# Split second layer norm of the last batch, router pair weights by sigmoid on ScalarE, and a new order of the first expert's opening work around the router

A Trainium2 kernel in raw Bass, reviewed for correctness before it was run.

## The reference

~~~python
import numpy as np
import jax
import jax.numpy as jnp
def _softmax(x, axis=-1):
    return jax.nn.softmax(x, axis=axis)
def _gelu(x):
    return jax.nn.gelu(x, approximate=True)
def _silu(x):
    return jax.nn.silu(x)
def _sigmoid(x):
    return jax.nn.sigmoid(x)
def _layernorm(x, axis=-1, eps=1e-05):
    m = jnp.mean(x, axis=axis, keepdims=True)
    v = jnp.var(x, axis=axis, keepdims=True)
    return (x - m) / jnp.sqrt(v + eps)
def _scatter_add(tgt, idx, src, axis=0):
    return tgt.at[idx].add(src)
def _segment_sum(src, seg, n):
    return jax.ops.segment_sum(src, seg, n)
kernel_name = 'mk_early_fusion_d1_tok_img1024_r4_f0baee'
def setup_inputs(seed: int=0):
    np.random.seed(seed)
    _w = jnp.asarray
    def _rec_inputs():
        import jax
        import jax.numpy as jnp
        _rk = jax.random.key(seed)
        x = -0.00016672 + 0.999947 * jax.random.normal(jax.random.fold_in(_rk, 1), (4, 3, 96, 96), jnp.float32)
        txt = 0.00222731 + 1.14264 * jax.random.normal(jax.random.fold_in(_rk, 2), (4, 512, 256), jnp.float32)
        return (x, txt)
    x, txt = _rec_inputs()
    def _L0_tok_setup():
        import jax, jax.numpy as jnp
        import numpy as np
        IN_CH, P, EMB, IMG_H, IMG_W = (3, 16, 256, 96, 96)
        N_PATCH = IMG_H // P * (IMG_W // P)
        key = jax.random.key(seed)
        k1, k2, k3, k4, k5 = jax.random.split(key, 5)
        x = jax.random.normal(k1, (64, IN_CH, IMG_H, IMG_W), dtype=jnp.float32)
        W = jax.random.normal(k2, (P * P * IN_CH, EMB), dtype=jnp.float32) * 0.02
        b = jax.random.normal(k3, (EMB,), dtype=jnp.float32) * 0.02
        cls_token = jax.random.normal(k4, (1, 1, EMB), dtype=jnp.float32)
        pos_emb = jax.random.normal(k5, (N_PATCH + 1, EMB), dtype=jnp.float32)
        return {'x': x, 'W': W, 'b': b, 'cls_token': cls_token, 'pos_emb': pos_emb}
    _L0_tok_all = _L0_tok_setup()
    _L0_tok_in = {k: v for k, v in _L0_tok_all.items() if k in ('W', 'b', 'cls_token', 'pos_emb')}
    del _L0_tok_all
    def _L0_attn_setup():
        import math
        import jax, jax.numpy as jnp
        import numpy as np
        B, T, C, H, DQK, DV = (2, 512, 256, 16, 64, 64)
        key = jax.random.key(seed)
        ks = jax.random.split(key, 5)
        x = jax.random.normal(ks[0], (B, T, C), dtype=jnp.float32)
        w_q = jax.random.normal(ks[1], (H, DQK, C), dtype=jnp.float32) / math.sqrt(C)
        w_k = jax.random.normal(ks[2], (H, DQK, C), dtype=jnp.float32) / math.sqrt(C)
        w_v = jax.random.normal(ks[3], (H, DV, C), dtype=jnp.float32) / math.sqrt(C)
        w_o = jax.random.normal(ks[4], (DV * H, C), dtype=jnp.float32) / math.sqrt(C)
        return {'x': x, 'w_q': w_q, 'w_k': w_k, 'w_v': w_v, 'w_o': w_o}
    _L0_attn_all = _L0_attn_setup()
    _L0_attn_in = {k: v for k, v in _L0_attn_all.items() if k in ('w_q', 'w_k', 'w_v', 'w_o')}
    del _L0_attn_all
    def _L0_ffn_setup():
        import jax, jax.numpy as jnp
        import numpy as np
        TOP_K = 2
        key = jax.random.key(seed)
        ks = jax.random.split(key, 5)
        B, T, D, E, F = (2, 512, 256, 8, 512)
        scale_d = 1.0 / np.sqrt(D)
        scale_f = 1.0 / np.sqrt(F)
        return {'x': jax.random.normal(ks[0], (B, T, D), jnp.float32), 'kernel_router_DE': jax.random.normal(ks[1], (D, E), jnp.float32) * scale_d, 'kernel_gating_EDF': jax.random.normal(ks[2], (E, D, F), jnp.float32) * scale_d, 'kernel_up_EDF': jax.random.normal(ks[3], (E, D, F), jnp.float32) * scale_d, 'kernel_down_EFD': jax.random.normal(ks[4], (E, F, D), jnp.float32) * scale_f}
    _L0_ffn_all = _L0_ffn_setup()
    _L0_ffn_in = {k: v for k, v in _L0_ffn_all.items() if k in ('kernel_router_DE', 'kernel_gating_EDF', 'kernel_up_EDF', 'kernel_down_EFD')}
    del _L0_ffn_all
    return {'x': x, 'txt': txt, 'L0_tok_W': _L0_tok_in['W'], 'L0_tok_b': _L0_tok_in['b'], 'L0_tok_cls_token': _L0_tok_in['cls_token'], 'L0_tok_pos_emb': _L0_tok_in['pos_emb'], 'L0_attn_w_q': _L0_attn_in['w_q'], 'L0_attn_w_k': _L0_attn_in['w_k'], 'L0_attn_w_v': _L0_attn_in['w_v'], 'L0_attn_w_o': _L0_attn_in['w_o'], 'L0_ffn_kernel_router_DE': _L0_ffn_in['kernel_router_DE'], 'L0_ffn_kernel_gating_EDF': _L0_ffn_in['kernel_gating_EDF'], 'L0_ffn_kernel_up_EDF': _L0_ffn_in['kernel_up_EDF'], 'L0_ffn_kernel_down_EFD': _L0_ffn_in['kernel_down_EFD']}
def reference(x, txt, L0_tok_W, L0_tok_b, L0_tok_cls_token, L0_tok_pos_emb, L0_attn_w_q, L0_attn_w_k, L0_attn_w_v, L0_attn_w_o, L0_ffn_kernel_router_DE, L0_ffn_kernel_gating_EDF, L0_ffn_kernel_up_EDF, L0_ffn_kernel_down_EFD):
    import jax
    import jax.numpy as jnp
    def _L0_tok_ref(x, W, b, cls_token, pos_emb):
        import jax, jax.numpy as jnp
        import numpy as np
        IN_CH, P, EMB, IMG_H, IMG_W = (3, 16, 256, 96, 96)
        N_PATCH = IMG_H // P * (IMG_W // P)
        B, C, H, Wd = x.shape
        p = P
        xp = x.reshape(B, C, H // p, p, Wd // p, p)
        xp = jnp.transpose(xp, (0, 2, 4, 3, 5, 1)).reshape(B, -1, p * p * C)
        tok = jnp.einsum('bnf,fe->bne', xp, W) + b
        cls = jnp.broadcast_to(cls_token, (B, 1, tok.shape[-1]))
        out = jnp.concatenate([cls, tok], axis=1) + pos_emb
        return out
    def _L0_attn_ref(x, w_q, w_k, w_v, w_o):
        import math
        import jax, jax.numpy as jnp
        import numpy as np
        B, T, C, H, DQK, DV = (2, 512, 256, 16, 64, 64)
        n, t, c = x.shape
        q = jnp.einsum('ntc,hdc->nhtd', x, w_q)
        k = jnp.einsum('ntc,hdc->nhtd', x, w_k)
        v = jnp.einsum('ntc,hdc->nhtd', x, w_v)
        scale = 1.0 / math.sqrt(w_q.shape[1])
        a = jnp.einsum('nhtd,nhsd->nhts', q, k) * scale
        causal = jnp.arange(t)[:, None] < jnp.arange(t)[None, :]
        a = jnp.where(causal[None, None, :, :], -jnp.inf, a)
        a = jax.nn.softmax(a, axis=3)
        y = jnp.einsum('nhts,nhsd->nthd', a, v).reshape(n, t, -1)
        return y @ w_o
    def _L0_ffn_ref(x, kernel_router_DE, kernel_gating_EDF, kernel_up_EDF, kernel_down_EFD):
        import jax, jax.numpy as jnp
        import numpy as np
        TOP_K = 2
        E = kernel_router_DE.shape[-1]
        x = x.astype(jnp.float32)
        router_logits_BTE = jnp.einsum('BTD,DE->BTE', x, kernel_router_DE)
        probs_BTE = jax.nn.softmax(router_logits_BTE.astype(jnp.float32), axis=-1)
        weights_BTX, indices_BTX = jax.lax.top_k(probs_BTE, TOP_K)
        norm_weights_BTX = jax.nn.softmax(weights_BTX, axis=-1)
        one_hot_BTXE = jax.nn.one_hot(indices_BTX, num_classes=E, dtype=jnp.float32)
        full_weights_BTE = jnp.sum(one_hot_BTXE * norm_weights_BTX[..., None], axis=2)
        gating_BTEF = jnp.einsum('BTD,EDF->BTEF', x, kernel_gating_EDF)
        fuse_BTEF = jax.nn.silu(gating_BTEF) * jnp.einsum('BTD,EDF->BTEF', x, kernel_up_EDF)
        down_BTED = jnp.einsum('BTEF,EFD->BTED', fuse_BTEF, kernel_down_EFD)
        out_BTD = jnp.einsum('BTED,BTE->BTD', down_BTED, full_weights_BTE)
        return out_BTD.astype(jnp.float32)
    h = _L0_tok_ref(x, L0_tok_W, L0_tok_b, L0_tok_cls_token, L0_tok_pos_emb)
    h = jnp.concatenate([h, txt], axis=1)
    h = h + _L0_attn_ref(_layernorm(h, axis=-1), L0_attn_w_q, L0_attn_w_k, L0_attn_w_v, L0_attn_w_o)
    h = h + _L0_ffn_ref(_layernorm(h, axis=-1), L0_ffn_kernel_router_DE, L0_ffn_kernel_gating_EDF, L0_ffn_kernel_up_EDF, L0_ffn_kernel_down_EFD)
    return h
_drawn_inputs = setup_inputs
def setup_inputs(seed=0):
    import zlib
    import numpy as np
    out = dict(_drawn_inputs(seed))
    spreads = {}
    factors = {}
    for name, (base, spread) in spreads.items():
        noise = np.random.default_rng([zlib.crc32(name.encode()), seed]).standard_normal(out[name].shape)
        drawn = base * np.exp(spread * noise) if base else spread * noise
        out[name] = jnp.asarray(drawn.astype(out[name].dtype))
    for name, factor in factors.items():
        out[name] = (out[name] * factor).astype(out[name].dtype)
    return out
~~~

## The kernel before

This version passed the check below.

Parts that the change does not touch are left out, as marked.

~~~python
import math
from contextlib import ExitStack
import concourse.bass as bass
from concourse import mybir
F32 = mybir.dt.float32
F32R = mybir.dt.float32r
ALU = mybir.AluOpType
ACT = mybir.ActivationFunctionType
AX = mybir.AxisListType
B, CH, IMG, P = 4, 3, 96, 16
C = 256
CC = C // 128
G = IMG // P
NP = G * G
TXT = 512
T0 = NP + 1
NT = 1 + TXT // 128
T = T0 + TXT
TP = 552
HT = TP // 2
H, D = 16, 64
HD = H * D
NPAIR = H // 2
E, F = 8, 512
FT = F // 128
WE = 2 * CC * F + FT * C
PIECES = [(k, min(k + 512, WE)) for k in range(0, WE, 512)]
LN_EPS = 1e-5
Q_SCALE = -1.0 / D ** 0.5
MASKED = 1e30
SIZE = [T0] + [128] * (NT - 1)
START = [0] + [T0 + 128 * i for i in range(NT - 1)]
SEEN = [START[i] + SIZE[i] for i in range(NT)]
P_AT = [sum(SEEN[:i]) for i in range(NT)]
P_LEN = P_AT[-1] + TP
NTOK = B * T
REST = B * TXT
CHUNKS = [(0, 512), (512, 1024), (1024, 1536), (1536, 1920), (1920, NTOK)]
X_ROWS = 3 * T0
DOWN = [(128 * k, 128) for k in range(B * (NT - 1))] + [(REST, X_ROWS), (REST + X_ROWS, T0)]
ND = len(DOWN)
# ... lines 42 to 44 left out
NTURN = NT
NS = NT * 2
DOWNWARD = tuple(reversed(range(NT)))
BY_DVE = (2, 1)
BY_POOL = [(i, h) for i in DOWNWARD for h in range(2) if (i, h) != BY_DVE]
TURNS = [range(0, 1), range(1, 3), range(3, 5)]
STARTED = [("xT", g) for g in range(len(TURNS))] + [("Q", 0), ("K", 0)] + [("S", 0, i) for i in DOWNWARD]
EARLY = 4
VALUES = [("V", i, half) for i in range(NT) for half in range(2)]
FIRST = STARTED[:len(TURNS) + 2] + [u for k, i in enumerate(DOWNWARD) for u in VALUES[2 * k:2 * k + 2] + [("S", 0, i)]]
ENDED = [("x2T", g) for g in range(len(TURNS))]
# ... lines 56 to 101 left out
def fusion_block_kernel(nc, x, txt, tok_w, tok_b, cls_token, pos_emb, w_q, w_k, w_v, w_o,
                        w_router, w_gate, w_up, w_down, out):
    ctx = ExitStack()
    with ctx:
        def sem(name):
            return ctx.enter_context(nc.semaphore(name))
        def keep(name, shape, dt=F32):
            return ctx.enter_context(nc.sbuf_tensor(name, shape, dt))
# ... lines 110 to 121 left out
        work = ctx.enter_context(nc.psum_tensor("work", [128, 4, 512], F32))
        turned = [ctx.enter_context(nc.psum_tensor(f"turned{h}", [128, 512], F32)) for h in range(2)]
        y_text = ctx.enter_context(nc.psum_tensor("y_text", [128, 512], F32))
        y_first = ctx.enter_context(nc.psum_tensor("y_first", [128, 512], F32))
        banks = [work[:, k, :] for k in range(4)] + [turned[0], turned[1], y_text, y_first]
        def load_expert(sp, e):
# ... lines 128 to 131 left out
            sp.dma_start(wraw[:, 2 * CC * F:].rearrange("p (f d) -> p f d", f=FT),
                         w_down[e].rearrange("(f p) d -> p f d", p=128)).then_inc(we_raw_in, 16)
        def split_upper(act, e, s, k):
            lo, hi = PIECES[k]
            act.wait_ge(we_raw_in, e * 48 + 48)
            nc.scalar.activation(wehi[s][:, lo:hi], wraw[:, lo:hi], ACT.Copy).then_inc(we_hi, 1)
        def split_lower(eng, e, s, k):
            lo, hi = PIECES[k]
            eng.wait_ge(we_hi, e * len(PIECES) + k + 1)
            eng.tensor_tensor(welo[s][:, lo:hi], wraw[:, lo:hi], wehi[s][:, lo:hi].bitcast(F32),
                                    ALU.subtract).then_inc(we_lo, 1)
        with ExitStack() as one:
            def sb(name, shape, dt=F32):
                return one.enter_context(nc.sbuf_tensor(name, shape, dt))
# ... lines 146 to 175 left out
            KP, DX = CH * P, P // 2
            tokw = v[0:2 * KP, :, :].rearrange("p a n -> p (a n)")[:, 0:DX * C].rearrange("p (d e) -> p d e", d=DX)
            COLS = 64 + T0
# ... lines 179 to 209 left out
            def batches(eng, begin, body):
# ... lines 211 to 213 left out
                body(B - 1, frame_of(B - 1, True), True)
            def norm_no(b, which, last=False):
                return 2 * b + (1 if which == 0 or last else 2)
            with nc.Block() as block:
                W_UNITS = [(m, c, half) for m in range(3) for c in range(CC) for half in range(2)]
                @block.sync
                def _(sp):
                    def load_txt(b):
                        sp.dma_start(acc[:, b * (NT - 1):(b + 1) * (NT - 1), :], txt[b].rearrange(
                            "(r p) c -> p r c", p=128)).then_inc(txt_in if b else txt0_in, 16)
                    def load_images(g):
                        for side in range(2):
# ... lines 226 to 263 left out
                def _(pool):
                    nc.gpsimd.memset(ident[:, :], 1.0).then_inc(ident_made, 1)
                    pool.wait_ge(ident_made, 1)
                    nc.gpsimd.affine_select(out=ident[:, :], in_=ident[:, :], pattern=[[-1, 128]],
                                            compare_op=ALU.is_equal, fill=0.0, base=0,
                                            channel_multiplier=1).then_inc(ident_made, 1)
                    nc.gpsimd.memset(minus_half[:, :], -0.5).then_inc(half_made, 1)
                    nc.gpsimd.memset(mask[:, :], 0.0).then_inc(mask_made, 1)
                    pool.wait_ge(mask_made, 1)
                    nc.gpsimd.affine_select(out=mask[:, :], in_=mask[:, :], pattern=[[-1, TP + START[-1]]],
                                            compare_op=ALU.is_ge, fill=MASKED, base=START[-1],
                                            channel_multiplier=1).then_inc(mask_made, 1)
                    pool.wait_ge(half_made, 1)
                    def rstd_of_all(n):
                        pool.wait_ge(eps_done, n + 1)
                        nc.gpsimd.tensor_tensor(rstd[:, :], var_eps[:, :], minus_half[:, :],
                                                ALU.pow).then_inc(rstd_done, 1)
                    def norm(b, p):
                        for k, i in enumerate(DOWNWARD):
                            pool.wait_ge(share_done, (b * NPAIR + p) * NT + k + 1)
                            for h in [h for h in range(2) if (i, h) in BY_POOL]:
                                rows = prob[0:SIZE[i], p % 2, h, P_AT[i]:P_AT[i] + SEEN[i]]
                                nc.gpsimd.tensor_tensor(
                                    rows, rows, share[0:SIZE[i], p % 2, i, h:h + 1].to_broadcast(
                                        [SIZE[i], SEEN[i]]), ALU.mult).then_inc(norm_done, 1)
                    def begin(fr):
                        rstd_of_all(0)
                        norm(0, 0)
                    def body(b, fr, last):
                        for p in range(NPAIR):
                            if p + 1 < NPAIR or not last:
                                norm(b, p + 1)
                            if p == NPAIR - 3 and not last:
                                rstd_of_all(norm_no(b, 0))
                        if last:
                            for k in range(len(PIECES)):
                                split_lower(pool, 0, 0, k)
                        rstd_of_all(norm_no(b, 1, last))
                    batches(pool, begin, body)
                @block.tensor
                def _(pe):
                    def patches(g):
                        pe.wait_ge(px_shifted[g], 16)
                        for d in range(DX):
# ... lines 308 to 329 left out
                    pe.sem_inc(pv_done, 1)
                    def claim(fr, u, after=None):
                        n = max(fr.before[u], fr.freed[after]) if after else fr.before[u]
                        if not (isinstance(fr.free0, int) and fr.free0 + n <= 0):
# ... lines 334 to 501 left out
                @block.scalar
                def _(act):
                    for n, (m, c, half) in enumerate(W_UNITS):
                        act.wait_ge(w_turned, n + 1)
                        nc.scalar.activation(whi[:, m, c, half * 512:(half + 1) * 512], work[:, n % 4, :], ACT.Copy,
                                             scale=Q_SCALE if m == 0 else 1.0).then_inc(w_hi, 1)
                    act.sem_inc(turn_done[0], 1)
                    act.sem_inc(y_done, 1)
                    def upper(fr, u, dst, src):
                        act.wait_ge(unit_ready, fr.is_ready(u))
                        nc.scalar.activation(dst, src, ACT.Copy).then_inc(hi_done, 1)
                    def upper_x(fr, groups=range(len(TURNS))):
# ... lines 514 to 522 left out
                    def expo(fr, p, i):
                        for h in range(2):
                            act.wait_ge(unit_free, fr.is_free(("S", p, i)) - 1 + h)
                            rows = prob[0:SIZE[i], p % 2, h, P_AT[i]:P_AT[i] + SEEN[i]]
                            nc.scalar.activation(rows, rows, ACT.Exp, scale=-1.0, bias=low[0:SIZE[i], p % 2, i, h:h + 1],
                                                 accum_out=total[0:SIZE[i], p % 2, i, h:h + 1]).then_inc(exp_done, 1)
                    def take_turned(b, p, j):
                        at_pair = b * NPAIR + p
                        act.wait_ge(turn_ready[0], at_pair * NTURN + j + 1)
                        act.wait_ge(pv_done, 1 + at_pair * NT + j - 1)
                        w = 512 - (START[max(j, 1)] - T0)
                        nc.scalar.activation(probT[0:SIZE[j], j % 2, 0, 0:w], turned[0][0:SIZE[j], 0:w],
                                             ACT.Copy).then_inc(turn_done[0], 1)
                    def take_first(b, p):
                        act.wait_ge(first0_ready, b * NPAIR + p + 1)
                        nc.scalar.activation(probT0[:, :, :], y_first[0:T0, 128:256].rearrange(
                            "p (h n) -> p h n", h=2)[:, :, 0:T0], ACT.Copy).then_inc(first0_done, 1)
                    def take_y(b, p):
                        act.wait_ge(y_ready, b * NPAIR + p + 1)
                        nc.scalar.activation(yT[:, p, 0:T0], y_first[:, 0:T0], ACT.Copy)
                        nc.scalar.activation(yT[:, p, T0:T], y_text[:, :], ACT.Copy).then_inc(y_done, 1)
                    def upper_wo(n):
                        k = slice(512 * n, 512 * n + 512)
                        act.wait_ge(wo_in, 16)
                        nc.scalar.activation(wohi[:, k], wo_raw[:, k], ACT.Copy).then_inc(wo_hi, 1)
                    def begin(fr):
                        for u in FIRST:
# ... lines 550 to 555 left out
                            elif u[0] != "V":
                                upper_qk(fr, u[0], 0)
                        act.wait_ge(wo_lo, NPAIR * C // 512)
                    def body(b, fr, last):
                        for p in range(NPAIR):
# ... lines 561 to 580 left out
                        take_y(b, NPAIR - 1)
                        act.wait_ge(y_done, 1 + (b + 1) * NPAIR)
                        for i in range(NT):
                            if i >= 2:
                                act.wait_ge(unit_ready, fr.is_ready(("O", i - 2)))
                            nc.scalar.activation(yhi[i % 2][:, :, 0:SIZE[i]], yT[:, :, START[i]:START[i] + SIZE[i]],
                                                 ACT.Copy).then_inc(yhi_done, 1)
# ... lines 588 to 592 left out
                def _(dve):
                    nc.vector.memset(px[:, :, 0:1, :], 0.0).then_inc(px_zero, 1)
                    nc.vector.memset(px[:, :, T0:65, :], 0.0).then_inc(px_zero, 1)
                    for t in (xhi, xlo):
                        nc.vector.memset(t[:, :, T:TP].bitcast(F32), 0.0).then_inc(pads, 1)
                    nc.vector.memset(var_eps[:, :], 1.0).then_inc(pads, 1)
                    def lower_weights(which):
                        for n, (m, c, half) in enumerate(W_UNITS):
# ... lines 601 to 605 left out
                            nc.vector.scalar_tensor_tensor(
                                out=dst, in0=work[:, n % 4, :], scalar=Q_SCALE if m == 0 else 1.0,
                                in1=top, op0=ALU.mult, op1=ALU.subtract).then_inc(w_lo, 1)
                    def add_patches(g):
                        dve.wait_ge(patch_ready, g + 1)
                        for side in range(2):
                            at = 64 * side
                            nc.vector.tensor_tensor(first[:, 2 * g + side, :], turned[g][at:at + T0, 0:C],
                                                    extra[:, 0, :], ALU.add).then_inc(patch_done, 1)
                    dve.sem_inc(unit_free, 1)
                    dve.sem_inc(turn_done[1], 1)
                    def h_tile(b, i):
                        if i == 0:
                            return first[:, bass.ds(b, 1), :].rearrange("p a c -> p (a c)")
                        return acc[:, bass.ds(b * (NT - 1) + (i - 1), 1), :].rearrange("p a c -> p (a c)")
                    def stats_of(b, i):
                        nc.vector.bn_stats(stats[0:SIZE[i], i, :], h_tile(b, i)).then_inc(stats_done, 1)
                    def mean_of_all(n):
                        dve.wait_ge(stats_done, (n + 1) * NT)
                        dve.sem_inc(passed_dve, 1)
                        for i in range(NT):
                            nc.vector.bn_aggr(mean_var[0:SIZE[i], i, :], stats[0:SIZE[i], i, :]).then_inc(aggr_done, 1)
                        dve.wait_ge(aggr_done, (n + 1) * NT)
                        nc.vector.tensor_scalar(var_eps[0:T0, 0:1], mean_var[0:T0, 0, 1:2], LN_EPS, None, ALU.add)
                        nc.vector.tensor_scalar(var_eps[:, 1:NT], mean_var[:, 1:NT, 1], LN_EPS, None,
                                                ALU.add).then_inc(eps_done, 1)
                    def xhat_of_all(b, n):
                        dve.wait_ge(rstd_done, n + 1)
                        for i in range(NT):
                            nc.vector.tensor_scalar(xhat[0:SIZE[i], i, :], h_tile(b, i), mean_var[0:SIZE[i], i, 0:1],
                                                    rstd[0:SIZE[i], i:i + 1], ALU.subtract, ALU.mult
                                                    ).then_inc(xhat_done, 1)
                    def lower(fr, u, dst, src, top):
                        dve.wait_ge(hi_done, fr.is_hi(u))
                        nc.vector.tensor_tensor(dst, src, top, ALU.subtract).then_inc(unit_free, 1)
                    def lower_x(fr, groups=range(len(TURNS))):
                        for g in groups:
# ... lines 643 to 680 left out
                    def norm_one(b, p):
# ... lines 682 to 684 left out
                        nc.vector.tensor_scalar(rows, rows, share[0:SIZE[i], p % 2, i, h:h + 1], None,
                                                ALU.mult).then_inc(norm_dve_done, 1)
                    def take_turned(b, p, j):
                        at_pair = b * NPAIR + p
# ... lines 689 to 693 left out
                    def lower_wo(n):
                        k = slice(512 * n, 512 * n + 512)
                        dve.wait_ge(wo_hi, n + 1)
                        nc.vector.tensor_tensor(wolo[:, k], wo_raw[:, k], wohi[:, k].bitcast(F32),
                                                ALU.subtract).then_inc(wo_lo, 1)
                    def begin(fr):
                        lower_weights(0)
                        dve.wait_ge(extra_in, 48)
                        nc.vector.tensor_tensor(extra[:, 0, :], extra[:, 0, :], extra[:, 1, :], ALU.add).then_inc(extra_done, 1)
                        dve.wait_ge(extra_done, 1)
                        dve.wait_ge(txt0_in, 16)
                        for i in range(1, NT):
                            stats_of(0, i)
                        add_patches(0)
                        dve.wait_ge(patch_done, 2)
                        stats_of(0, 0)
                        dve.wait_ge(pads, 3)
                        mean_of_all(0)
                        lower_weights(1)
                        xhat_of_all(0, 0)
                        lower_weights(2)
                        for u in FIRST:
                            if u[0] == "xT":
                                lower_x(fr, [u[1]])
                                if u[1] == len(TURNS) - 1:
                                    add_patches(1)
                            elif u[0] == "V":
                                take_values(fr, [u])
                            elif u[0] == "S":
                                i = u[2]
                                if i == NT - 1:
# ... lines 725 to 737 left out
                    def body(b, fr, last):
                        for p in range(NPAIR):
# ... lines 740 to 743 left out
                            take_turned(b, p, 0)
                            if more and nxt == 0:
                                lower_qk(fr, "Q", nxt)
                            if more:
                                lower_qk(fr, "K", nxt)
                            take_turned(b, p, 1)
                            if p < NT and not last:
                                stats_of(b + 1, p)
                            if p == NPAIR - 3 and not last:
                                mean_of_all(norm_no(b, 0))
                            if p == NPAIR - 2 and not last:
                                xhat_of_all(b + 1, norm_no(b, 0))
                            for j in range(NT):
                                if more:
                                    masked(fr, nxt, NT - 1 - j)
                                if j + 2 < NT:
                                    take_turned(b, p, j + 2)
                                if more and j + 3 < NT:
                                    shares(b, p + 1, NT - 1 - j)
                            if more:
# ... lines 764 to 770 left out
                        def lower_y(i):
                            dve.wait_ge(yhi_done, b * NT + i + 1)
                            nc.vector.tensor_tensor(ylo[i % 2][:, :, 0:SIZE[i]], yT[:, :, START[i]:START[i] + SIZE[i]],
                                                    yhi[i % 2][:, :, 0:SIZE[i]].bitcast(F32), ALU.subtract
                                                    ).then_inc(ylo_done, 1)
                        lower_y(0)
                        if not last:
                            take_values(fr, VALUES[:2])
                        lower_y(1)
                        if not last:
                            take_values(fr, VALUES[2:EARLY])
                        for i in range(NT):
                            u = ("O", i)
                            dve.wait_ge(unit_ready, fr.is_ready(u))
                            nc.vector.tensor_tensor(h_tile(b, i), work[0:SIZE[i], fr.banks[u][0], 0:C], h_tile(b, i),
                                                    ALU.add).then_inc(unit_free, 1)
                            dve.wait_ge(unit_free, fr.is_free(u))
                            dve.sem_inc(passed_dve, 1)
                            stats_of(b, i)
                            if i + 2 < NT:
                                lower_y(i + 2)
                        n = norm_no(b, 1, last)
                        mean_of_all(n)
                        if not last:
                            take_values(fr, VALUES[EARLY:EARLY + 2])
                        xhat_of_all(b, n)
                        if not last:
                            take_values(fr, VALUES[EARLY + 2:])
                        for g in range(len(TURNS)):
                            u = ("x2T", g)
                            lo, hi = turned_tokens(g)
                            dve.wait_ge(unit_ready, fr.is_ready(u))
# ... lines 803 to 809 left out
        with ExitStack() as two:
            def sb(name, shape, dt=F32):
                return two.enter_context(nc.sbuf_tensor(name, shape, dt))
# ... lines 813 to 818 left out
            mixed = sb("mixed", [128, 2, C])
            logitT = sb("logitT", [E, NTOK])
            logit = sb("logit", [128, ND, E])
            pr = sb("pr", [128, ND, E])
            eq = sb("eq", [128, ND, E])
            ahead = sb("ahead", [128, E])
            euler = sb("euler", [128, ND])
            one_hot = sb("one_hot", [128, 2, ND, E])
            gatew = sb("gatew", [128, ND, E])
            wcol = sb("wcol", [128, 2, ND])
            r1 = sb("r1", [128, 8, ND])
            moved = sem("moved")
            x2_hi, x2_lo = sem("x2_hi"), sem("x2_lo")
            l_ready, l_done, l_zero, lt_ready, lt_done = (
                sem(n) for n in ("l_ready", "l_done", "l_zero", "lt_ready", "lt_done"))
            step = sem("step")
            ahead_made, x2_lo_rest = sem("ahead_made"), sem("x2_lo_rest")
            power_asked, power_given = sem("power_asked"), sem("power_given")
            exp_asked, exp_given = sem("exp_asked"), sem("exp_given")
            gu_ready, silu_done, fuse_done, fhi_done, flo_done = (
                sem(n) for n in ("gu_ready", "silu_done", "fuse_done", "fhi_done", "flo_done"))
            down_ready, down_done = sem("down_ready"), sem("down_done")
            wcol_done, stored = sem("wcol_done"), sem("stored")
            NC = len(CHUNKS)
            GU_AHEAD, DOWN_AHEAD = 1, 4
            NG = NC * FT
            SPLITS = [(c, lo, hi) for lo, hi in CHUNKS for c in range(CC)]
# ... lines 846 to 850 left out
            with nc.Block() as block:
# ... lines 852 to 888 left out
                STEPS = [(c + 1, c) for c in range(NC - 1)] + [(NC, NC - 1)]
                @block.gpsimd
                def _(pool):
                    nc.gpsimd.memset(logit[:, :, :], 0.0).then_inc(l_zero, 1)
                    for k in range(E):
                        nc.gpsimd.memset(ahead[:, k:k + 1], float(E - k)).then_inc(ahead_made, 1)
                    nc.gpsimd.memset(euler[:, :], math.e).then_inc(ahead_made, 1)
                    for n in range(CC, len(SPLITS)):
                        c, lo, hi = SPLITS[n]
                        pool.wait_ge(x2_hi, n + 1)
                        nc.gpsimd.tensor_tensor(x2lo[:, c, lo:hi], x2T[:, c, lo:hi], x2hi[:, c, lo:hi].bitcast(F32),
                                                ALU.subtract).then_inc(x2_lo_rest, 1)
                    pool.wait_ge(ahead_made, E + 1)
                    pool.wait_ge(power_asked, 1)
                    nc.gpsimd.tensor_tensor(r1[:, 3, :], euler[:, :], r1[:, 2, :], ALU.pow).then_inc(power_given, 1)
                @block.tensor
                def _(pe):
                    pe.sem_inc(down_ready, 1)
                    def logits(n):
                        lo, hi = CHUNKS[n]
                        if n >= 2:
# ... lines 910 to 914 left out
                    def gate_up(e, s, c, f):
                        lo, hi = CHUNKS[c]
                        bank = 2 * ((c * FT + f) % 2)
                        if not (isinstance(e, int) and e == 0 and c * FT + f == 0):
                            pe.wait_ge(fuse_done, GU_AHEAD + e * NG + c * FT + f - 1)
                        for w, what in enumerate(("gate", "up")):
                            dst = work[:, bank + w, 0:hi - lo]
# ... lines 922 to 928 left out
                    def down(e, s, c, t):
# ... lines 930 to 932 left out
                        if t == 0:
                            pe.wait_ge(flo_done, e * NG + (c + 1) * FT)
                        pe.wait_ge(down_done, DOWN_AHEAD + e * ND + n - 3)
                        dst = dbanks[(s * ND + n) % 4][0:rows, 0:C]
                        for f in range(FT):
# ... lines 938 to 978 left out
                def _(act):
                    def upper_x2(n):
                        c, lo, hi = SPLITS[n]
                        nc.scalar.activation(x2hi[:, c, lo:hi], x2T[:, c, lo:hi], ACT.Copy).then_inc(x2_hi, 1)
                    def gate(e, s, c, f):
                        n = c * FT + f
                        w = CHUNKS[c][1] - CHUNKS[c][0]
                        act.wait_ge(gu_ready, e * NG + n + 1)
                        nc.scalar.activation(silu[:, n % 2, 0:w], work[:, 2 * (n % 2), 0:w],
                                             ACT.Silu).then_inc(silu_done, 1)
                    def upper(e, s, c, f):
                        n = c * FT + f
                        w = CHUNKS[c][1] - CHUNKS[c][0]
                        act.wait_ge(fuse_done, GU_AHEAD + e * NG + n + 1)
                        nc.scalar.activation(fhi[:, (s * NC + c) % 2, f, 0:w], fuse[:, n % 2, 0:w],
                                             ACT.Copy).then_inc(fhi_done, 1)
                    def body(e, s, last):
                        for c, before in STEPS:
# ... lines 997 to 1000 left out
                            for f in range(FT):
                                gate(*nxt, f)
                                if f == 0:
                                    upper(e, s, before, FT - 1)
                                    act.wait_ge(down_ready, 1 + e * ND + tiles_before(c - 1))
                                else:
                                    upper(*nxt, f - 1)
                                if c < 4 and f % 2 and not last:
                                    split_upper(act, e + 1, 1 - s, 2 * (c - 1) + f // 2)
                    def take_logits(n):
                        lo, hi = CHUNKS[n]
                        act.wait_ge(lt_ready, n + 1)
                        nc.scalar.activation(logitT[:, lo:hi], dbanks[2 + n % 2][0:E, 0:hi - lo], ACT.Copy).then_inc(lt_done, 1)
                    for n in range(CC):
                        upper_x2(n)
                    for n in range(NC):
                        take_logits(n)
                        for k in range(CC * (n + 1), min(CC * (n + 2), len(SPLITS))):
                            upper_x2(k)
                    act.wait_ge(exp_asked, 1)
                    nc.scalar.activation(pr[:, :, :], pr[:, :, :], ACT.Exp).then_inc(exp_given, 1)
                    for f in range(FT):
                        gate(0, 0, 0, f)
                        if f:
                            upper(0, 0, 0, f - 1)
                    experts(act, body)
                @block.vector
                def _(dve):
                    dve.sem_inc(fuse_done, GU_AHEAD)
                    dve.sem_inc(down_done, DOWN_AHEAD)
                    def lower_x2(n):
                        c, lo, hi = SPLITS[n]
                        dve.wait_ge(x2_hi, n + 1)
                        nc.vector.tensor_tensor(x2lo[:, c, lo:hi], x2T[:, c, lo:hi], x2hi[:, c, lo:hi].bitcast(F32),
                                                ALU.subtract).then_inc(x2_lo, 1)
                    def fused(e, s, c, f):
                        n = c * FT + f
                        w = CHUNKS[c][1] - CHUNKS[c][0]
# ... lines 1039 to 1041 left out
                        nc.vector.tensor_tensor(fuse[:, n % 2, 0:w], work[:, 2 * (n % 2) + 1, 0:w],
                                                silu[:, n % 2, 0:w], ALU.mult).then_inc(fuse_done, 1)
                    def lower(e, s, c, f):
                        n = c * FT + f
                        w = CHUNKS[c][1] - CHUNKS[c][0]
                        fs = (s * NC + c) % 2
                        dve.wait_ge(fhi_done, e * NG + n + 1)
                        nc.vector.tensor_tensor(flo[:, fs, f, 0:w], fuse[:, n % 2, 0:w],
                                                fhi[:, fs, f, 0:w].bitcast(F32), ALU.subtract).then_inc(flo_done, 1)
                    def add(e, s, c, t):
                        k = chunk_tiles(c)[t]
                        rows = DOWN[k][1]
                        n = tiles_before(c) + t
                        dve.wait_ge(down_ready, 1 + e * ND + n + 1)
                        dst = acc_of(k)
                        nc.vector.scalar_tensor_tensor(out=dst, in0=dbanks[(s * ND + n) % 4][0:rows, 0:C],
                                                       scalar=wcol[0:rows, s, k:k + 1], in1=dst,
                                                       op0=ALU.mult, op1=ALU.add).then_inc(down_done, 1)
                    def body(e, s, last):
                        nc.vector.tensor_copy(wcol[:, s, :], gatew[:, :, bass.ds(e, 1)].rearrange("p k a -> p (k a)")
# ... lines 1062 to 1083 left out
                    links = [0]
                    def link(ins):
                        ins.then_inc(step, 1)
                        links[0] += 1
# ... lines 1088 to 1090 left out
                    def ask_exp():
                        link(nc.vector.tensor_reduce(r1[:, 0, :], logit[:, :, :], AX.X, ALU.max))
                        nc.vector.tensor_tensor(pr[:, :, :], logit[:, :, :], spread(r1[:, 0, :]),
                                                ALU.subtract).then_inc(exp_asked, 1)
                    def highest(n, to):
                        link(nc.vector.tensor_reduce(r1[:, to, :], pr[:, :, :], AX.X, ALU.max))
# ... lines 1097 to 1100 left out
                        link(nc.vector.tensor_tensor(one_hot[:, n, :, :], eq[:, :, :], spread(r1[:, 7, :]), ALU.is_equal))
                    def first_expert():
                        dve.wait_ge(exp_given, 1)
                        link(nc.vector.tensor_reduce(r1[:, 7, :], pr[:, :, :], AX.X, ALU.add))
                        link(nc.vector.reciprocal(r1[:, 0, :], r1[:, 7, :]))
                        link(nc.vector.tensor_tensor(pr[:, :, :], pr[:, :, :], spread(r1[:, 0, :]), ALU.mult))
                        dve.wait_ge(ahead_made, E)
                        highest(0, 1)
                    def second_expert():
                        link(nc.vector.scalar_tensor_tensor(out=pr[:, :, :], in0=one_hot[:, 0, :, :], scalar=-2.0,
                                                            in1=pr[:, :, :], op0=ALU.mult, op1=ALU.add))
                        highest(1, 4)
                        nc.vector.tensor_tensor(r1[:, 2, :], r1[:, 4, :], r1[:, 1, :], ALU.subtract).then_inc(power_asked, 1)
                    def weights_of_both():
                        dve.wait_ge(power_given, 1)
                        link(nc.vector.tensor_scalar(r1[:, 5, :], r1[:, 3, :], 1.0, None, ALU.add))
                        link(nc.vector.reciprocal(r1[:, 6, :], r1[:, 5, :]))
                        link(nc.vector.tensor_tensor(r1[:, 7, :], r1[:, 3, :], r1[:, 6, :], ALU.mult))
                        link(nc.vector.tensor_tensor(gatew[:, :, :], one_hot[:, 0, :, :], spread(r1[:, 6, :]), ALU.mult))
                        link(nc.vector.tensor_tensor(eq[:, :, :], one_hot[:, 1, :, :], spread(r1[:, 7, :]), ALU.mult))
                        link(nc.vector.tensor_tensor(gatew[:, :, :], gatew[:, :, :], eq[:, :, :], ALU.add))
                    for n in range(CC):
                        lower_x2(n)
                    dve.wait_ge(l_ready, 1)
                    full = B * (NT - 1)
                    bank = turned[0][:, 0:ND * E].rearrange("p (k e) -> p k e", e=E)
                    dve.wait_ge(l_zero, 1)
                    for rows, a, b in ((128, 0, full), (X_ROWS, full, full + 1), (T0, full + 1, ND)):
                        nc.vector.tensor_copy(logit[0:rows, a:b, :], bank[0:rows, a:b, :]).then_inc(l_done, 1)
                    dve.wait_ge(l_done, 3)
                    ask_exp()
                    for f in range(FT):
                        fused(0, 0, 0, f)
                        if f:
                            lower(0, 0, 0, f - 1)
                        if f == 0:
                            first_expert()
                        elif f == 1:
                            second_expert()
                        elif f == 2:
                            weights_of_both()
                    dve.wait_ge(moved, 16 * B)
                    experts(dve, body)
    return nc
_INS = ["x", "txt", "L0_tok_W", "L0_tok_b", "L0_tok_cls_token", "L0_tok_pos_emb", "L0_attn_w_q", "L0_attn_w_k",
        "L0_attn_w_v", "L0_attn_w_o", "L0_ffn_kernel_router_DE", "L0_ffn_kernel_gating_EDF",
        "L0_ffn_kernel_up_EDF", "L0_ffn_kernel_down_EFD"]
def kernel(**inputs):
    import numpy as np
    import concourse.bacc as bacc
    from concourse.bass_utils import run_bass_kernel_spmd
    nc = bacc.Bacc("TRN2", target_bir_lowering=False, num_devices=1)
    arrays, args = {}, []
    for name in _INS:
        a = np.ascontiguousarray(inputs[name])
        arrays[f"in_{name}"] = a
        args.append(nc.dram_tensor(f"in_{name}", a.shape, mybir.dt.from_np(a.dtype), kind="ExternalInput").ap())
    args.append(nc.dram_tensor("out", (B, T, C), F32, kind="ExternalOutput").ap())
# ... lines 1159 to 1162 left out
~~~

## The change

The change shortens two serial stretches around the hand-over from attention to the experts. In the last batch, the second layer norm handles tiles 0 to 3 while tile 4 is still awaited, so mean, rstd and xhat are done in two parts. In the router, the two expert weights, a softmax over two probabilities, become two ScalarE sigmoids of their difference, replacing a GpSimd power and a VectorE reciprocal chain. The first gate/up units of expert 0 now run on ScalarE and VectorE before the router's softmax, so the wait for the turned logits is filled.

~~~diff
--- before.py
+++ after.py
@@ -1,5 +1,4 @@
-import math
 from contextlib import ExitStack
 import concourse.bass as bass
 from concourse import mybir
 F32 = mybir.dt.float32
@@ -273,11 +272,11 @@
                     nc.gpsimd.affine_select(out=mask[:, :], in_=mask[:, :], pattern=[[-1, TP + START[-1]]],
                                             compare_op=ALU.is_ge, fill=MASKED, base=START[-1],
                                             channel_multiplier=1).then_inc(mask_made, 1)
                     pool.wait_ge(half_made, 1)
-                    def rstd_of_all(n):
-                        pool.wait_ge(eps_done, n + 1)
-                        nc.gpsimd.tensor_tensor(rstd[:, :], var_eps[:, :], minus_half[:, :],
+                    def rstd_of(n, lo=0, hi=NT):
+                        pool.wait_ge(eps_done, n + 1 + (1 if lo else 0))
+                        nc.gpsimd.tensor_tensor(rstd[:, lo:hi], var_eps[:, lo:hi], minus_half[:, lo:hi],
                                                 ALU.pow).then_inc(rstd_done, 1)
                     def norm(b, p):
                         for k, i in enumerate(DOWNWARD):
                             pool.wait_ge(share_done, (b * NPAIR + p) * NT + k + 1)
@@ -286,20 +285,23 @@
                                 nc.gpsimd.tensor_tensor(
                                     rows, rows, share[0:SIZE[i], p % 2, i, h:h + 1].to_broadcast(
                                         [SIZE[i], SEEN[i]]), ALU.mult).then_inc(norm_done, 1)
                     def begin(fr):
-                        rstd_of_all(0)
+                        rstd_of(0)
                         norm(0, 0)
                     def body(b, fr, last):
                         for p in range(NPAIR):
                             if p + 1 < NPAIR or not last:
                                 norm(b, p + 1)
                             if p == NPAIR - 3 and not last:
-                                rstd_of_all(norm_no(b, 0))
+                                rstd_of(norm_no(b, 0))
                         if last:
                             for k in range(len(PIECES)):
                                 split_lower(pool, 0, 0, k)
-                        rstd_of_all(norm_no(b, 1, last))
+                            rstd_of(norm_no(b, 1, last), 0, NT - 1)
+                            rstd_of(norm_no(b, 1, last), NT - 1, NT)
+                        else:
+                            rstd_of(norm_no(b, 1))
                     batches(pool, begin, body)
                 @block.tensor
                 def _(pe):
                     def patches(g):
@@ -619,20 +621,22 @@
                             return first[:, bass.ds(b, 1), :].rearrange("p a c -> p (a c)")
                         return acc[:, bass.ds(b * (NT - 1) + (i - 1), 1), :].rearrange("p a c -> p (a c)")
                     def stats_of(b, i):
                         nc.vector.bn_stats(stats[0:SIZE[i], i, :], h_tile(b, i)).then_inc(stats_done, 1)
-                    def mean_of_all(n):
-                        dve.wait_ge(stats_done, (n + 1) * NT)
+                    def mean_of(n, lo, hi):
+                        dve.wait_ge(stats_done, n * NT + hi)
                         dve.sem_inc(passed_dve, 1)
-                        for i in range(NT):
+                        for i in range(lo, hi):
                             nc.vector.bn_aggr(mean_var[0:SIZE[i], i, :], stats[0:SIZE[i], i, :]).then_inc(aggr_done, 1)
-                        dve.wait_ge(aggr_done, (n + 1) * NT)
-                        nc.vector.tensor_scalar(var_eps[0:T0, 0:1], mean_var[0:T0, 0, 1:2], LN_EPS, None, ALU.add)
-                        nc.vector.tensor_scalar(var_eps[:, 1:NT], mean_var[:, 1:NT, 1], LN_EPS, None,
+                        dve.wait_ge(aggr_done, n * NT + hi)
+                        if lo == 0:
+                            nc.vector.tensor_scalar(var_eps[0:T0, 0:1], mean_var[0:T0, 0, 1:2], LN_EPS, None, ALU.add)
+                        rest = slice(max(lo, 1), hi)
+                        nc.vector.tensor_scalar(var_eps[:, rest], mean_var[:, rest, 1], LN_EPS, None,
                                                 ALU.add).then_inc(eps_done, 1)
-                    def xhat_of_all(b, n):
-                        dve.wait_ge(rstd_done, n + 1)
-                        for i in range(NT):
+                    def xhat_of(b, n, lo, hi):
+                        dve.wait_ge(rstd_done, n + 1 + (1 if lo else 0))
+                        for i in range(lo, hi):
                             nc.vector.tensor_scalar(xhat[0:SIZE[i], i, :], h_tile(b, i), mean_var[0:SIZE[i], i, 0:1],
                                                     rstd[0:SIZE[i], i:i + 1], ALU.subtract, ALU.mult
                                                     ).then_inc(xhat_done, 1)
                     def lower(fr, u, dst, src, top):
@@ -707,11 +711,11 @@
                         add_patches(0)
                         dve.wait_ge(patch_done, 2)
                         stats_of(0, 0)
                         dve.wait_ge(pads, 3)
-                        mean_of_all(0)
+                        mean_of(0, 0, NT)
                         lower_weights(1)
-                        xhat_of_all(0, 0)
+                        xhat_of(0, 0, 0, NT)
                         lower_weights(2)
                         for u in FIRST:
                             if u[0] == "xT":
                                 lower_x(fr, [u[1]])
@@ -749,11 +753,11 @@
                             take_turned(b, p, 1)
                             if p < NT and not last:
                                 stats_of(b + 1, p)
                             if p == NPAIR - 3 and not last:
-                                mean_of_all(norm_no(b, 0))
+                                mean_of(norm_no(b, 0), 0, NT)
                             if p == NPAIR - 2 and not last:
-                                xhat_of_all(b + 1, norm_no(b, 0))
+                                xhat_of(b + 1, norm_no(b, 0), 0, NT)
                             for j in range(NT):
                                 if more:
                                     masked(fr, nxt, NT - 1 - j)
                                 if j + 2 < NT:
@@ -778,8 +782,9 @@
                             take_values(fr, VALUES[:2])
                         lower_y(1)
                         if not last:
                             take_values(fr, VALUES[2:EARLY])
+                        n = norm_no(b, 1, last)
                         for i in range(NT):
                             u = ("O", i)
                             dve.wait_ge(unit_ready, fr.is_ready(u))
                             nc.vector.tensor_tensor(h_tile(b, i), work[0:SIZE[i], fr.banks[u][0], 0:C], h_tile(b, i),
@@ -788,13 +793,17 @@
                             dve.sem_inc(passed_dve, 1)
                             stats_of(b, i)
                             if i + 2 < NT:
                                 lower_y(i + 2)
-                        n = norm_no(b, 1, last)
-                        mean_of_all(n)
-                        if not last:
+                            if last and i >= NT - 2:
+                                mean_of(n, 0 if i < NT - 1 else NT - 1, i + 1)
+                        if last:
+                            xhat_of(b, n, 0, NT - 1)
+                            xhat_of(b, n, NT - 1, NT)
+                        else:
+                            mean_of(n, 0, NT)
                             take_values(fr, VALUES[EARLY:EARLY + 2])
-                        xhat_of_all(b, n)
+                            xhat_of(b, n, 0, NT)
                         if not last:
                             take_values(fr, VALUES[EARLY + 2:])
                         for g in range(len(TURNS)):
                             u = ("x2T", g)
@@ -821,9 +830,8 @@
             logit = sb("logit", [128, ND, E])
             pr = sb("pr", [128, ND, E])
             eq = sb("eq", [128, ND, E])
             ahead = sb("ahead", [128, E])
-            euler = sb("euler", [128, ND])
             one_hot = sb("one_hot", [128, 2, ND, E])
             gatew = sb("gatew", [128, ND, E])
             wcol = sb("wcol", [128, 2, ND])
             r1 = sb("r1", [128, 8, ND])
@@ -832,9 +840,9 @@
             l_ready, l_done, l_zero, lt_ready, lt_done = (
                 sem(n) for n in ("l_ready", "l_done", "l_zero", "lt_ready", "lt_done"))
             step = sem("step")
             ahead_made, x2_lo_rest = sem("ahead_made"), sem("x2_lo_rest")
-            power_asked, power_given = sem("power_asked"), sem("power_given")
+            pair_asked, pair_given = sem("pair_asked"), sem("pair_given")
             exp_asked, exp_given = sem("exp_asked"), sem("exp_given")
             gu_ready, silu_done, fuse_done, fhi_done, flo_done = (
                 sem(n) for n in ("gu_ready", "silu_done", "fuse_done", "fhi_done", "flo_done"))
             down_ready, down_done = sem("down_ready"), sem("down_done")
@@ -891,17 +899,13 @@
                 def _(pool):
                     nc.gpsimd.memset(logit[:, :, :], 0.0).then_inc(l_zero, 1)
                     for k in range(E):
                         nc.gpsimd.memset(ahead[:, k:k + 1], float(E - k)).then_inc(ahead_made, 1)
-                    nc.gpsimd.memset(euler[:, :], math.e).then_inc(ahead_made, 1)
                     for n in range(CC, len(SPLITS)):
                         c, lo, hi = SPLITS[n]
                         pool.wait_ge(x2_hi, n + 1)
                         nc.gpsimd.tensor_tensor(x2lo[:, c, lo:hi], x2T[:, c, lo:hi], x2hi[:, c, lo:hi].bitcast(F32),
                                                 ALU.subtract).then_inc(x2_lo_rest, 1)
-                    pool.wait_ge(ahead_made, E + 1)
-                    pool.wait_ge(power_asked, 1)
-                    nc.gpsimd.tensor_tensor(r1[:, 3, :], euler[:, :], r1[:, 2, :], ALU.pow).then_inc(power_given, 1)
                 @block.tensor
                 def _(pe):
                     pe.sem_inc(down_ready, 1)
                     def logits(n):
@@ -1016,14 +1020,20 @@
                     for n in range(NC):
                         take_logits(n)
                         for k in range(CC * (n + 1), min(CC * (n + 2), len(SPLITS))):
                             upper_x2(k)
+                    gate(0, 0, 0, 0)
+                    gate(0, 0, 0, 1)
+                    upper(0, 0, 0, 0)
                     act.wait_ge(exp_asked, 1)
                     nc.scalar.activation(pr[:, :, :], pr[:, :, :], ACT.Exp).then_inc(exp_given, 1)
-                    for f in range(FT):
-                        gate(0, 0, 0, f)
-                        if f:
-                            upper(0, 0, 0, f - 1)
+                    gate(0, 0, 0, 2)
+                    upper(0, 0, 0, 1)
+                    gate(0, 0, 0, 3)
+                    upper(0, 0, 0, 2)
+                    act.wait_ge(pair_asked, 1)
+                    nc.scalar.activation(r1[:, 6, :], r1[:, 2, :], ACT.Sigmoid, scale=-1.0)
+                    nc.scalar.activation(r1[:, 7, :], r1[:, 2, :], ACT.Sigmoid).then_inc(pair_given, 1)
                     experts(act, body)
                 @block.vector
                 def _(dve):
                     dve.sem_inc(fuse_done, GU_AHEAD)
@@ -1109,37 +1119,34 @@
                     def second_expert():
                         link(nc.vector.scalar_tensor_tensor(out=pr[:, :, :], in0=one_hot[:, 0, :, :], scalar=-2.0,
                                                             in1=pr[:, :, :], op0=ALU.mult, op1=ALU.add))
                         highest(1, 4)
-                        nc.vector.tensor_tensor(r1[:, 2, :], r1[:, 4, :], r1[:, 1, :], ALU.subtract).then_inc(power_asked, 1)
+                        nc.vector.tensor_tensor(r1[:, 2, :], r1[:, 4, :], r1[:, 1, :], ALU.subtract).then_inc(pair_asked, 1)
                     def weights_of_both():
-                        dve.wait_ge(power_given, 1)
-                        link(nc.vector.tensor_scalar(r1[:, 5, :], r1[:, 3, :], 1.0, None, ALU.add))
-                        link(nc.vector.reciprocal(r1[:, 6, :], r1[:, 5, :]))
-                        link(nc.vector.tensor_tensor(r1[:, 7, :], r1[:, 3, :], r1[:, 6, :], ALU.mult))
+                        dve.wait_ge(pair_given, 1)
                         link(nc.vector.tensor_tensor(gatew[:, :, :], one_hot[:, 0, :, :], spread(r1[:, 6, :]), ALU.mult))
                         link(nc.vector.tensor_tensor(eq[:, :, :], one_hot[:, 1, :, :], spread(r1[:, 7, :]), ALU.mult))
                         link(nc.vector.tensor_tensor(gatew[:, :, :], gatew[:, :, :], eq[:, :, :], ALU.add))
                     for n in range(CC):
                         lower_x2(n)
+                    fused(0, 0, 0, 0)
+                    fused(0, 0, 0, 1)
+                    lower(0, 0, 0, 0)
                     dve.wait_ge(l_ready, 1)
+                    dve.wait_ge(l_zero, 1)
                     full = B * (NT - 1)
                     bank = turned[0][:, 0:ND * E].rearrange("p (k e) -> p k e", e=E)
-                    dve.wait_ge(l_zero, 1)
                     for rows, a, b in ((128, 0, full), (X_ROWS, full, full + 1), (T0, full + 1, ND)):
                         nc.vector.tensor_copy(logit[0:rows, a:b, :], bank[0:rows, a:b, :]).then_inc(l_done, 1)
                     dve.wait_ge(l_done, 3)
                     ask_exp()
-                    for f in range(FT):
-                        fused(0, 0, 0, f)
-                        if f:
-                            lower(0, 0, 0, f - 1)
-                        if f == 0:
-                            first_expert()
-                        elif f == 1:
-                            second_expert()
-                        elif f == 2:
-                            weights_of_both()
+                    first_expert()
+                    fused(0, 0, 0, 2)
+                    lower(0, 0, 0, 1)
+                    second_expert()
+                    fused(0, 0, 0, 3)
+                    lower(0, 0, 0, 2)
+                    weights_of_both()
                     dve.wait_ge(moved, 16 * B)
                     experts(dve, body)
     return nc
 _INS = ["x", "txt", "L0_tok_W", "L0_tok_b", "L0_tok_cls_token", "L0_tok_pos_emb", "L0_attn_w_q", "L0_attn_w_k",
~~~

## The check

The check is the build for the chip, then a run in the instruction-level simulator with its race detector on. The run must end, and the outputs must be finite and agree with the reference within bounds. The ways it can end:

A. it passes
B. a data race: two accesses to the same memory (SBUF, PSUM or DRAM) that nothing orders, a PSUM bank conflict among them
C. a semaphore race: a wait that different increments can meet, or an increment or clear that is not ordered with a wait and can change what the wait sees
D. deadlock or hang: instructions wait on each other for ever, whether the build finds the cycle, the simulator stops, or the run times out
E. NaN or inf turns up in an output or on the way
F. wrong values: finite, but they differ from the reference by more than the check allows
G. a read of memory that was never written or still holds another tile's data, or an access out of bounds
H. the build refuses the kernel: no space, an operand or instruction that the hardware rules do not allow, or a check of the builder such as low-precision accumulation
I. the chip stops the program with an error

## The review, before the run

**Split norm, counts.** `norm_no(3, 1, True)` is 7, so seven norms precede it. They leave `stats_done` and `aggr_done` at 35, and `eps_done` and `rstd_done` at 7.
- At i = 3, `mean_of(7, 0, 4)` waits for `stats_done` 39, which is exactly what four `stats_of` calls give. It then waits for `aggr_done` 39 and raises `eps_done` to 8.
- At i = 4, `mean_of(7, 4, 5)` waits for 40 and 40 and raises `eps_done` to 9.
- GpSimd waits for 8, then 9, and raises `rstd_done` to 8, then 9. `xhat_of` waits for the same two values.
- Full calls still give one increment each, and `n * NT + hi` equals the old `(n + 1) * NT`.

**Split norm, data.** GpSimd may read `var_eps[:, 0:4]` while VectorE writes `var_eps[:, 4:5]`. VectorE may read `rstd[:, 0:4]` while GpSimd writes `rstd[:, 4:5]`. The columns are disjoint, as with the already accepted traffic on `share`. Rows T0..127 of column 0 still hold the memset 1.0. The slice `max(lo, 1):hi` gives 1:5, 1:4 and 4:5, so no column is lost. `xhat_done` still gets five increments in tile order.

**`passed_dve`.** It gains one increment in the last batch. Every visible use sits between a wait and a `bn_stats` or `bn_aggr`, as a carrier for the wait. No visible wait reads it.

**Sigmoid weights.** `r1[:, 2]` is p2 − p1 = d. Then sigmoid(−d) = 1/(1+e^d) is the first weight and sigmoid(d) = e^d/(1+e^d) is the second, the same as before. All 128 partitions are initialised, because `logit` is zeroed first.

ScalarE overwrites `r1[:, 7]`, which `highest` used. That read is linked through `step` before the subtract that raises `pair_asked`. Only the second sigmoid raises `pair_given`; ScalarE runs in order, and `take_y` already uses that pattern. `ahead_made` now ends at 8, and its remaining waiter asks for `E` = 8. Mixing Silu, Exp and Sigmoid costs table loads; the Trainium skill's "ScalarE: Activation LUTs" says a compiler pass puts a load before each activation that needs one.

**New order, cycle hunt.**
- ScalarE: gate0, gate1, upper0, exp, gate2, upper1, gate3, upper2, sigmoids.
- VectorE: fused0, fused1, lower0, logit copies, `ask_exp`, `first_expert`, fused2, lower1, `second_expert`, fused3, lower2, weights.
- fused0 and fused1 need gate0 and gate1. lower0 needs upper0, which needs fused0.
- exp needs `ask_exp`, and fused2 needs gate2, which follows exp.
- The sigmoids need `second_expert`, and weights need the sigmoids. No cycle exists.
- `gate_up(f)` waits for `fuse_done` ≥ f from a start of 1. So units 0 and 1 are free to go, unit 2 needs fused0 and unit 3 needs fused1.

**Buffers.** The relative order of gate/upper and of fused/lower is unchanged, so `silu[:, n % 2]` and `fuse[:, n % 2]` keep their protection. `turned[0]` holds the turned logits. The first `down` waits for `flo_done` ≥ 4, and the fourth `lower` comes in `body`, after the copies. Early fused work reads `work` banks, not `turned[0]`. `wcol` reads `gatew` after the final link, and `moved` is still awaited before `experts`.

**Leftovers.** The visible uses of `math`, `euler`, `power_asked`, `power_given` and the old helper names are all replaced. `D ** 0.5` needs no `math`.

**Least trust.** TensorE's order between the logit turns and `gate_up(0, 0, 0, 0)` is not shown. A wait there on `l_done` before units 0 or 1 would now hang, because the copies follow fused1 and lower0. Nothing visible needs such a wait, since `flo_done` already guards the bank. The old VectorE order ran fused0 only after `l_ready`, so TensorE cannot have had units 2 or 3 ahead of the turns.

Chances: A 89%, B 3%, C 1%, D 3%, E 0.5%, F 1.5%, G 0.5%, H 1.3%, I 0.2%.

Forecast: A

## The result

The version passed the check.

## Why

The run ended with values inside the bounds and the race detector silent. These orderings explain that.

**Two-part norm.** Norm 7 starts with `stats_done` and `aggr_done` at 35 and `eps_done` and `rstd_done` at 7. `dve.wait_ge(stats_done, n * NT + hi)` asks for 39, then 40. In the last batch tiles 0 to 4 reach `stats_of` in index order on VectorE alone, so 39 can only mean tiles 0 to 3.

GpSimd's `pool.wait_ge(eps_done, n + 1 + (1 if lo else 0))` asks for 8, then 9, and `xhat_of` asks the same of `rstd_done`. If the term `(1 if lo else 0)` were missing on GpSimd, its second part would be released by the first part's increment. It could then read `var_eps[:, 4:5]` with nothing ordering it after VectorE's write: a race, or an old variance for the last tile. If it were missing in `xhat_of`, the same would happen to `rstd[:, 4:5]`.

While one part is in use the other is written, but only in other columns. `rest = slice(max(lo, 1), hi)` gives 1:5, 1:4 and 4:5, and column 0 is written under `if lo == 0`, so each column is covered once per norm.

**Order of the opening work.** VectorE runs `fused` 0 and 1 and `lower` 0 before the logit copies and `ask_exp`. ScalarE runs `gate` 0 and 1 and `upper` 0 before `act.wait_ge(exp_asked, 1)`. On these two engines, everything placed before the exchange therefore depends only on work placed before it.

Moving `fused(0, 0, 0, 2)` ahead of `ask_exp()` would have closed a cycle. On ScalarE the wait for `exp_asked` stands before `gate(0, 0, 0, 2)`. On VectorE `fused` 2 would stand before the instruction that raises `exp_asked`. `fused` 2 needs the result of `gate` 2, so each engine would wait for the other. That variant was not run.

**Two-slot buffers.** `gate` 2 rewrites slot 0 of `silu`. It follows `upper` 0, whose wait `GU_AHEAD + e * NG + n + 1` = 2 proves that `fused` 0 has read the slot. `fused` 2 rewrites slot 0 of `fuse` after `lower` 0, which waited for `upper` 0. The same holds one step later for unit 3.

**TensorE.** The change does not touch its program. `gate_up` waits for `fuse_done` of at least f (f > 0), and the count starts at 1, so units 0 and 1 need no `fused`. A wait on `l_done` ahead of those units would have hung this version, because the copies now follow `fused` 1. The run ended, so no such blocking wait exists.

**Pair weights.** With d in `r1[:, 2]`, sigmoid(−d) is 1/(1+e^d) and sigmoid(d) is e^d/(1+e^d), the two values that the removed power and reciprocal chain computed. Dropping `scale=-1.0`, or swapping rows 6 and 7, would have given finite wrong weights; neither was run. Only the second sigmoid raises `pair_given`. The first precedes it on the same engine, and the detector accepted that, as it accepted the same shape in `take_y` before.

**Not settled.** The bodies of `link`, `highest` and `fused` are partly left out, so the waits inside them are inferred from the pass. The margin by which the sigmoid weights agree is not shown, nor is any gain in speed.

## On a chip

The pass leaves open how close the chip's own sigmoid comes: the Trainium skill's "ScalarE: Activation LUTs" describes it as a table of cubics with an error budget of 40 ULP, and says that a function missing from the active table gives a wrong result without a fault. It also leaves open whether the first sigmoid's write has landed when the second one raises `pair_given`; the code relies on ScalarE's order there, and nothing shown measures that case. No run on a chip is shown.

## The review in hindsight

The forecast was right. The deciding step was the cycle hunt: it listed both engines' new orders side by side and used `fuse_done`, starting at 1, to show that units 0 and 1 wait for no `fused`. The norm counts of 39 and 40, 8 and 9 closed the other risky place.

The review named TensorE's unseen order as the place of least trust and said which wait would hang; the run's end rules that wait out. Its inference from the earlier version was sound: that version ran `fused` 0 only after `l_ready`, so a unit 2 ahead of the turns would have hung it.

At least two statements rest on lines left out above. The remark that `flo_done` guards `turned[0]` takes the down projection to be what reuses that bank, while the definition of `dbanks` is not printed. The remark that the read of `r1[:, 7]` "is linked through `step`" takes `link` to wait as well as increment. The pass agrees with both but does not show the lines.

## What to carry to other kernels

When one step guarded by a semaphore is split into two parts, and that semaphore now gets one increment per part instead of one for the whole step, raise the threshold of the second part, and of every later wait on the same semaphore, at every engine that waits (here the split norm is the last, so no later wait exists), and check that the tiles are counted in the order in which the parts take them. When independent work is moved in front of an exchange between two engines, write both orders side by side and check that everything ahead of the exchange depends only on work ahead of it; include the engine whose program did not change. An earlier passing order limits what the unchanged engine can be waiting for.
